# A change to a kernel

A Trainium2 kernel in raw Bass. Each change is traced through the code before it is run; then its result is given, and at the end why.

## The inputs

From the reference program:

~~~python
kernel_name = 'mk_xattn_ffn_d1_seqx_r2_4f4bd9'
~~~

The reference program's inputs, by name, type and shape:

~~~text
x: float32 [8, 512, 2048]
ctx_4096: float32 [8, 512, 2048]
L0_ffn_A_w: float32 [512, 2048]
L0_ffn_B_w: float32 [2048, 512]
L0_ffn_Wq_w: float32 [16, 2048]
L0_ffn_keys: float32 [64, 16]
~~~

## The kernel

This version passes the check below. Parts that the changes do not touch are left out, as marked.

~~~python
from contextlib import ExitStack
import numpy as np
import concourse.bass as bass
from concourse import mybir
F32 = mybir.dt.float32
F32R = mybir.dt.float32r
ALU = mybir.AluOpType
ACT = mybir.ActivationFunctionType
B, L, D = 8, 512, 2048
P = 128
CH = 512
GPB = D // CH
# ... lines 13 to 18 left out
NFFN, EXPERTS, RANK, RDIM, TOPE = 512, 64, 8, 16, 16
SCALING = 2.0
TOKENS = B * L
TT = TOKENS // P
KD = D // P
KN = NFFN // P
PARTS = 8
RING = 4
# ... lines 27 to 105 left out
def build_program(nc, x, ctx, a_w, b_w, wq_w, keys, tables, out):
    with ExitStack() as st:
# ... lines 108 to 115 left out
        def sem(name):
            return st.enter_context(nc.semaphore(name))
# ... lines 118 to 122 left out
        rstd2, shift2 = sb("rstd2", [P, 1]), sb("shift2", [P, 1])
# ... lines 124 to 149 left out
        rows = [sb(f"rows{n}", [P, D]) for n in range(2)]
        xin, cin = sb("xin", [P, D // 2]), sb("cin", [P, D // 2])
        a_in = under("a_in", [P, KD, NFFN])
        a_lo, a_hi = sb("a_lo", [P, KD, NFFN], F32R), sb("a_hi", [P, KD, NFFN], F32R)
        rows += [sb(f"rows{n}", [P, D]) for n in range(2, RING)]
        xn, xt = sb("xn", [P, D]), sb("xt", [P, 2, KD, P], F32R)
        xt_full = xn[:].rearrange("p (q m n) -> p q m n", q=4, n=P)
        wq, keys4, q_sb = sb("wq", [P, KD, 32]), sb("keys4", [P, EXPERTS]), sb("q_sb", [P, P])
# ... lines 158 to 161 left out
        zg = sb("zg", [P, NFFN])
        zt_hi, zt_lo = sb("zt_hi", [P, KN, P], F32R), sb("zt_lo", [P, KN, P], F32R)
        b_in = under("b_in", [P, 4, KN, 512])
        b_lo, b_hi = sb("b_lo", [P, 4, KN, 512], F32R), sb("b_hi", [P, 4, KN, 512], F32R)
        tp_ps = [ps(f"tp{n}", [P, 4, P]) for n in range(2)]
        z_ps, sc_ps, zt_ps = ps("z", [P, NFFN]), ps("score_sums", [P, 512]), ps("zt", [P, KN, P])
        out_ps = [ps(f"out{n}", [P, 512]) for n in range(2)]
        tp_ps.append(ps("tp2", [P, 4, P]))
        tp_ps.append(zt_ps)
        start_loaded = [sem(f"start_loaded{n}") for n in range(GPB)]
        tables_loaded, fwd_loaded, x0_half = sem("tables_loaded"), sem("fwd_loaded"), sem("x0_half")
        stat_loaded, stat_used = sem("stat_loaded"), sem("stat_used")
        stat_summed, near_done, norm_part = sem("stat_summed"), sem("near_done"), sem("norm_part")
        count_set, quarter_meant, quarter_used = sem("count_set"), sem("quarter_meant"), sem("quarter_used")
        norm_step, root_done, norm_ready = sem("norm_step"), sem("root_done"), sem("norm_ready")
        consts_set, off_summed, off_squared = sem("consts_set"), sem("off_summed"), sem("off_squared")
        x_loaded = [sem(f"x_loaded{n}") for n in range(2)]
        v_loaded, last_loaded, normed = sem("v_loaded"), sem("last_loaded"), sem("normed")
        v1_loaded = sem("v1_loaded")
        x_half, x_ready, v_half, v_ready = sem("x_half"), sem("x_ready"), sem("v_half"), sem("v_ready")
        evac_ready, evac_act, evac_dve, minus_done = sem("evac_ready"), sem("evac_act"), sem("evac_dve"), sem("minus_done")
        dc_scaled, dc_ready, dc_put = sem("dc_scaled"), sem("dc_ready"), sem("dc_put")
        w_copied, cyc_folded, edges_done = sem("w_copied"), sem("cyc_folded"), sem("edges_done")
        last_copied, z_part = sem("last_copied"), sem("z_part")
        half_set, norm2_step = sem("half_set"), sem("norm2_step")
        cin2_loaded, xin2_loaded = sem("cin2_loaded"), sem("xin2_loaded")
        pair_ready, prod_ready, add_done = sem("pair_ready"), sem("prod_ready"), sem("add_done")
        lag_ready, cos_copied, lag_folded, low_copied, corr_summed = (
            sem("lag_ready"), sem("cos_copied"), sem("lag_folded"), sem("low_copied"), sem("corr_summed"))
        topk_step = [sem(f"topk_step{t}") for t in range(CT)]
        exp_done, inv_done, picked = sem("exp_done"), sem("inv_done"), sem("picked")
        weighted, w_folded, first_folded = sem("weighted"), sem("w_folded"), sem("first_folded")
        even_copied, att_done, stored = sem("even_copied"), sem("att_done"), sem("stored")
        rows_loaded = [[sem(f"rows_loaded{n}_{h}") for h in range(2)] for n in range(RING)]
        small_loaded, xin_loaded, out_stored = sem("small_loaded"), sem("xin_loaded"), sem("out_stored")
        cin_loaded, c_added = sem("cin_loaded"), sem("c_added")
        part_loaded = [sem(f"part_loaded{n}") for n in range(PARTS)]
        part_hi, part_lo, pool_low = sem("part_hi"), sem("part_lo"), sem("pool_low")
# ... lines 200 to 205 stand in the diff
            sem("route_step"), sem("gate_exp"), sem("gate_step"), sem("gate_ready"))
        z_ready, zg_ready, zt_ready, zt_hi_done, zt_lo_done = (
            sem("z_ready"), sem("zg_ready"), sem("zt_ready"), sem("zt_hi_done"), sem("zt_lo_done"))
        out_ready, out_taken = sem("out_ready"), sem("out_taken")
        x_t = x.rearrange("b (j p) d -> b p j d", p=P)
        ctx_t = ctx.rearrange("b (j p) d -> b p j d", p=P)
        att_t = out.rearrange("b (j p) d -> b p j d", p=P)
        x_halves = x.rearrange("b l d -> (b l) d").rearrange("(h p) d -> h p d", p=P // 2)
        out_quarters, out_eighths = (out.rearrange("b l d -> (b l) d").rearrange("(h p) d -> h p d", p=P // n) for n in (4, 8))
        out_halves = out.rearrange("b l d -> (b l) d").rearrange("(h p) d -> h p d", p=P // 2)
        def at_tile(arr, t, pieces=2):
            return arr[bass.ds(pieces * t, pieces)].rearrange("h p d -> (h p) d")
        def quarter(r, off):
            return (3 + r + off) % GPB, (3 + r + off) // GPB
        def at_group(arr, k, r, off):
            q, later = quarter(r, off)
            return arr[bass.ds(k + later, 1), :, :, q * CH:(q + 1) * CH].rearrange("o p j c -> (o p) j c")
        def turned(l):
            return (pair_ps[:, 2, :], evac_ps[0][:], pair_ps[:, 3, :], evac_ps[1][:])[l]
        def turned_last(l):
            return (lag_ps[0][:], evac_ps[0][:], lag_ps[1][:], evac_ps[1][:])[l]
        def left_in(t):
            return evac_ps[t][:] if t < 2 else lag_ps[t - 2][:]
        def is_step(i, n):
            return isinstance(i, int) and i == n
        def evac_cyc(i, n):
            return n if is_step(i, 0) else 12 * i - 4 + n
        def evac_neg(i, n):
            return 4 + n if is_step(i, 0) else 12 * i + n
        def evac_wt(i, n):
# ... lines 236 to 255 left out
        LAST_ORDER = (1, 0, 3, 2)
        W_EDGES = 3
        CYC_FOLDS = 4
        def folded_of(g, t):
            return first_folded if g == GROUPS - 1 and t < 2 else w_folded
        NORM_OPS = LT
        NORM_PARTS = 1 + 2 * LT
        NORM_STEPS = LT + 1
        def steps(body):
            for i in range(GROUPS + 1):
                k, r = (i - 3) // GPB, (i - 3) % GPB
                body(k, r, i < GROUPS, i >= 1, i + 1 < GROUPS, k + 2 < B)
        def part_of(n, a, b):
            if n < 4:
                return a[:, 4 * n:4 * n + 4, :].rearrange("p m c -> p (m c)")
            return b[:, n - 4, :, :].rearrange("p m c -> p (m c)")
        HALVES = (slice(0, D // 2), slice(D // 2, D))
        cin2, xin2 = (p_f[:, 2 * n:2 * n + 2, :].rearrange("p t c -> p (t c)") for n in range(2))
        def partner(j):
            return j - j % RING + (j % RING ^ 1)
        def tile_count(k, j):
            return 16 * (k + j // RING + 1)
        def tp_at(t, q):
            return 4 * t + q
        def bank_of(t, q):
            return q % 2 if is_step(t, 0) else q
        def out_at(t, q):
            return 4 * t + q
        def z_bank(u):
            return out_ps[1] if is_step(u, 1) else z_ps
        def out_bank_of(u, q):
# ... lines 287 to 292 stand in the diff
            body(0, -1, 3, True, False, True)
            for r in range(RING):
                body(1 + r, 0, r, True, True, True)
            with eng.Fori(1, TT // RING - 1) as k:
                for r in range(RING):
                    body(RING * k + 1 + r, k, r, True, True, True)
            for r in range(RING):
                u = TT - RING + 1 + r
                body(u, TT // RING - 1, r, u < TT, True, u + 1 < TT)
        block = st.enter_context(nc.Block())
        @block.sync
        def _(sp):
            def load_x(k, r, off):
                sp.dma_start(xfs[(3 + r + off) % 2][:], at_group(x_t, k, r, off)).then_inc(x_loaded[(3 + r + off) % 2], 16)
            def load_v(k, r, off):
                sp.dma_start(vf[:], at_group(ctx_t, k, r, off)).then_inc(v_loaded, 16)
            def load_last(k, r, off):
                q, later = quarter(r, off)
                row = ctx[bass.ds(k + later, 1), LAST_ROW:LAST_ROW + 1, q * CH:(q + 1) * CH].rearrange("o p c -> (o p) c")
                sp.dma_start(v_last[:], row.broadcast_to((P, CH))).then_inc(last_loaded, 16)
            def load_stat(k, r, dst, signal):
                sp.dma_start(dst, x_t[bass.ds(k + 2, 1), :, :, r * CH:(r + 1) * CH]
                             .rearrange("o p j c -> (o p) j c")).then_inc(signal, 16)
            for q, buf in enumerate((e[:], pick[:], p_f[:], r_f[:, 4:8, :])):
                load_stat(-2, q, buf, start_loaded[q])
                if q == 1:
                    load_v(-1, 1, 0)
            sp.dma_start(fwd[:].rearrange("p n m -> p (n m)"), tables["fwd"]).then_inc(fwd_loaded, 16)
            sp.dma_start(ones[:], tables["ones"]).then_inc(fwd_loaded, 16)
            load_last(-1, 1, 0)
# ... lines 323 to 361 left out
            def load_rows(k, j, h):
                slot = j % RING
                sp.dma_start(rows[slot][:, HALVES[h]], at_tile(out_halves, RING * k + j)[:, HALVES[h]]).then_inc(rows_loaded[slot][h], 16)
# ... lines 365 to 377 left out
            def store_half(u, r, h):
                sp.wait_ge(out_taken, out_at(u - 1, 2 * h + 1) + 1)
                to = at_tile(out_eighths, u - 1, 8) if h == 0 else at_tile(out_quarters, u - 1, 4)
                sp.dma_start(to[:, HALVES[h]], rows[r][:, HALVES[h]]).then_inc(out_stored, 16)
            def store_last(r):
                to = at_tile(out_eighths, TT - 1, 8)
                for q in range(4):
                    sp.wait_ge(out_taken, out_at(TT - 1, q) + 1)
                    cols = slice(q * 512, (q + 1) * 512)
                    sp.dma_start(to[:, cols], rows[r][:, cols]).then_inc(out_stored, 16)
# ... lines 388 to 398 left out
                load_part(0)
                sp.wait_ge(evac_dve, 2 * i + 2)
                sp.wait_ge(dc_ready, i + 1)
                load_part(1)
                load_part(2)
                load_others(0, 0, 1)
                sp.wait_ge(prod_ready, prod_w(i, 3) + 1)
                sp.wait_ge(dc_put, i)
                load_part(3)
                load_others(0, 1, 0)
                sp.wait_ge(lag_ready, CT * GROUPS)
                sp.dma_start(cin2, at_tile(out_halves, partner(1))[:, HALVES[1]]).then_inc(cin2_loaded, 16)
                sp.dma_start(xin2, at_tile(x_halves, 1)[:, HALVES[1]]).then_inc(xin2_loaded, 16)
            def last_step(i):
                sp.wait_ge(evac_ready, evac_wt(i, 3) + 1)
                for h in range(2):
                    load_rows(0, 2, h)
                load_others(0, 2, 0)
                sp.wait_ge(prod_ready, prod_w(i, 1) + 1)
                for h in range(2):
                    load_rows(0, 3, h)
                sp.wait_ge(pair_ready, pair_w(i, 3) + 1)
                sp.dma_start(wq[:].rearrange("p m r -> p (m r)"), wq_w).then_inc(small_loaded, 16)
                sp.dma_start(keys4[:], keys).then_inc(small_loaded, 16)
                load_part(4)
                load_partner(0, 2, 1)
                sp.wait_ge(add_done, prod_w(i, 3) + 1)
                load_part(5)
                load_part(6)
                load_input(0, 2, 1)
# ... lines 429 to 438 stand in the diff
                    load_others(k, 4 + r, 0)
                if is_step(u, 1):
                    sp.wait_ge(stored, 16 * GROUPS)
                if is_step(u, TT):
                    store_last(r)
                elif b:
                    store_half(u, r, 0)
                    if later_tile(u + 1):
                        sp.wait_ge(out_stored, 16 * (2 * u - 1))
                        load_rows(k, 4 + r, 0)
                    store_half(u, r, 1)
            each_tile(sp, tile_step)
            sp.wait_ge(out_stored, 2 * 16 * (TT + 1))
        @block.tensor
        def _(pe):
            def split_mm(out, lhs_hi, lhs_lo, rhs_hi, rhs_lo, start, stop):
                nc.tensor.matmul(out, lhs_hi, rhs_hi, start=start, stop=False)
                nc.tensor.matmul(out, lhs_hi, rhs_lo, start=False, stop=False)
                return nc.tensor.matmul(out, lhs_lo, rhs_hi, start=False, stop=stop)
            def turn_tile(t, q):
                if q == 0:
                    pe.wait_ge(xn_ready, t + 1)
                n = tp_at(t, q)
                if is_step(t, 0):
                    if q >= 2:
                        pe.wait_ge(tp_lo, n - 1)
                elif is_step(t, 1):
                    if q == 2:
                        pe.wait_ge(att_done, GROUPS)
                elif q == 3:
                    pe.wait_ge(zt_hi_done, t - 1)
                    pe.wait_ge(zt_lo_done, t - 1)
                for m in range(4):
                    last = nc.tensor.transpose(tp_ps[bank_of(t, q)][:, m, :], xn[:, (4 * q + m) * P:(4 * q + m + 1) * P], ident[:])
                last.then_inc(tp_ready, 1)
# ... lines 474 to 486 left out
            def body(k, r, a, b, f, s):
# ... lines 488 to 579 left out
                def weights_spectrum(n):
# ... lines 581 to 593 left out
                    for part in (1, 0) if n == 0 and is_step(i, GROUPS) else (0, 1):
# ... lines 595 to 599 left out
                        to = pair_ps[:, 2 * (n % 2) + part, :]
                        if blk < 2:
                            last = nc.tensor.matmul(to, wts[:, 2 * blk + part, :], w_cyc[:, (blk + part) % 2 * 2 + part, :],
                                                    start=True, stop=True)
                        else:
                            for h in range(2):
                                last = nc.tensor.matmul(to, wts[:, 4 * blk - 4 + 2 * part + h, :],
# ... lines 607 to 677 left out
            def tile_step(u, k, r, a, b, f):
# ... lines 679 to 695 left out
                if a:
# ... lines 697 to 700 left out
                    for kt in range(KD):
# ... lines 702 to 707 left out
                                turn_tile(1, q)
                        if is_step(u, 1) and kt == 8:
                            for q in range(4):
                                queries(1, q)
                            pe.wait_ge(tp_lo, tp_at(1, 3) + 1)
                            turn_z()
                        if is_step(u, 0) and kt % 4 == 0:
                            pe.wait_ge(part_hi, kt // 4 + 1)
                            pe.wait_ge(part_lo, kt // 4 + 1)
                        if is_step(u, 0) and kt == 4:
                            score_experts()
                        last = split_mm(z_bank(u)[:], xt[:, 0, kt, :], xt[:, 1, kt, :], a_hi[:, kt, :], a_lo[:, kt, :],
                                        kt == 0, kt == KD - 1)
                        if is_step(u, 0) and kt in (3, 7, 11):
                            last.then_inc(z_part, 1)
                    last.then_inc(z_ready, 1)
                    if b:
                        score_experts()
                def out_bank(q):
                    if is_step(u, 1):
                        pe.wait_ge(part_hi, 4 + q + 1)
                        if q in (0, 2):
                            pe.wait_ge(pool_low, q // 2 + 1)
                        else:
                            pe.wait_ge(part_lo, 5 if q == 1 else 6)
                        if q == 3:
                            pe.wait_ge(zg_ready, 2)
                    if not (is_step(u, 1) and q != 2):
                        pe.wait_ge(out_taken, out_at(u - 1, q) - 1)
                    for m in range(KN):
# ... lines 738 to 748 stand in the diff
                        out_bank(q)
                        if is_step(u, TT - 1) and q == 1:
                            turn_z(TT)
            each_tile(pe, tile_step)
        @block.vector
        def _(dve):
            held = [0]
            def hold(sem_, value):
                dve.wait_ge(sem_, value)
                nc.vector.memset(pace[:, held[0] % 32:held[0] % 32 + 1], 0.0)
                held[0] += 1
            def statistics(src, q, n, tiles=range(LT)):
                for j in tiles:
                    op = nc.vector.bn_stats(bn_x[:, j, q, :], src[:, j, :])
                    if n is not None:
                        op.then_inc(stat_used, 1)
            def means(m):
                records = 6 * GPB if m == 0 else 6 * GPB - 3
                for j in range(LT):
                    nc.vector.bn_aggr(norm_x[0][:, j, :], bn_x[:, j, :, :].rearrange("p g s -> p (g s)")[:, 0:records]).then_inc(norm_step, 1)
            def later_sums(m):
                dve.wait_ge(stat_used, LT * GPB * m)
                dve.wait_ge(norm_ready, NORM_OPS * m)
                nc.vector.tensor_reduce(off_mean[:], sum_x[:], mybir.AxisListType.X, ALU.add).then_inc(off_summed, 1)
                nc.vector.tensor_reduce(norm_x[0][:, :, 0], sum_x[:, :, 0:GPB], mybir.AxisListType.X, ALU.add).then_inc(norm_step, 1)
            def later_variance(m):
                dve.wait_ge(off_squared, 2 * (m - 1))
                nc.vector.tensor_reduce(norm_x[0][:, :, 1], square_x[:], mybir.AxisListType.X, ALU.add).then_inc(norm_step, LT - 1)
            def first_normalizers():
                mv, y = norm_x
# ... lines 779 to 789 left out
                for n in range(2):
                    dve.wait_ge(normed, 2 * n + 2)
                    nc.vector.tensor_tensor(half_fold[:, n, :], xf[:, 2 * n, :], xf[:, 2 * n + 1, :], ALU.add)
                    nc.vector.tensor_tensor(half_fold[:, 2 + n, :], xf[:, 2 * n, :], xf[:, 2 * n + 1, :], ALU.subtract).then_inc(x_half if n else x0_half, 1)
                dve.wait_ge(x0_half, 1)
                dve.wait_ge(x_half, 1)
                nc.vector.tensor_tensor(xf[:, 0:2, :], half_fold[:, 0:4:2, :], half_fold[:, 1:4:2, :], ALU.add)
                nc.vector.tensor_tensor(xf[:, 2:4, :], half_fold[:, 0:4:2, :], half_fold[:, 1:4:2, :], ALU.subtract).then_inc(x_ready, 1)
            def invert(m):
                dve.wait_ge(root_done, 3 * m + 3)
                nc.vector.reciprocal(norm_x[1][:, :, 1], norm_x[1][:, :, 1]).then_inc(norm_step, 1)
            nc.vector.memset(pace[:], 0.0)
            for q, buf in enumerate((e[:], pick[:], p_f[:], r_f[:, 4:8, :])):
                dve.wait_ge(start_loaded[q], 16)
                statistics(buf, q, 0 if q == GPB - 1 else None)
            hold(stat_used, LT)
            means(0)
            invert(0)
            nc.vector.memset(bn_x[:, :, GPB - 1, 0:1], float(CH)).then_inc(count_set, 1)
            first_normalizers()
            first_fold()
            mean2, root2, near2 = norm_x[0][:, 0, :], norm_x[1][:, 0, 0:1], norm_x[1][:, 0, 1:2]
            bn_x2 = bn_x[:, 0, :, :]
            half2, minus2 = norm_x[1][:, 1, 0:1], norm_x[1][:, 1, 1:2]
            def part_low(n):
                dve.wait_ge(part_hi, n + 1)
                nc.vector.tensor_tensor(part_of(n, a_lo, b_lo), part_of(n, a_in, b_in), part_of(n, a_hi, b_hi).bitcast(F32),
                                        ALU.subtract).then_inc(part_lo, 1)
            def tile_low(t, q):
                dve.wait_ge(tp_hi, tp_at(t, q) + 1)
# ... lines 820 to 825 stand in the diff
                    nc.vector.bn_stats(bn_x2[:, q, :], rows[slot][:, q * 512:(q + 1) * 512]).then_inc(stat2_step, 1)
            def tile_mean(t):
                hold(stat2_step, 9 * t + 4)
                if not is_step(t, 0):
                    hold(norm2_ready, 2 * t)
                nc.vector.bn_aggr(mean2, bn_x2.rearrange("p g s -> p (g s)")).then_inc(stat2_step, 1)
                dve.wait_ge(stat2_step, 9 * t + 5)
                nc.vector.tensor_scalar(root2, mean2[:, 1:2], EPS, None, ALU.add).then_inc(stat2_step, 1)
                nc.vector.tensor_scalar(half2, mean2[:, 1:2], EPS, -0.5, ALU.add, ALU.mult).then_inc(stat2_step, 1)
                nc.vector.tensor_scalar(minus2, mean2[:, 0:1], -1.0, None, ALU.mult).then_inc(stat2_step, 1)
            def invert_root(t):
                dve.wait_ge(root2_done, t + 1)
                nc.vector.reciprocal(near2, near2).then_inc(stat2_step, 1)
            def body(k, r, a, b, f, s):
                i = 4 * k + 3 + r
                cur, before = (r + 1) % 2, r % 2
                def products(idx, pair, vs, cos_plus=0.0, sin_plus=0.0):
                    c_ps, s_ps = (pair_ps[:, 2 * pair + part, :].unsqueeze(1).broadcast_to((P, 2, CH)) for part in range(2))
                    slot = prod[:, pair, :, :]
                    if not (isinstance(idx, int) and idx < 2):
                        dve.wait_ge(add_done, idx - 1)
                    if cos_plus:
                        nc.vector.scalar_tensor_tensor(slot[:, 0:2, :], c_ps, cos_plus, vs[:, 0:2, :], ALU.add, ALU.mult)
                    else:
                        nc.vector.tensor_tensor(slot[:, 0:2, :], c_ps, vs[:, 0:2, :], ALU.mult)
                    if sin_plus:
                        op = nc.vector.scalar_tensor_tensor(slot[:, 2:4, :], s_ps, sin_plus, vs[:, 1:3, :], ALU.add, ALU.mult)
                    else:
                        op = nc.vector.tensor_tensor(slot[:, 2:4, :], s_ps, vs[:, 1:3, :], ALU.mult)
                    op.then_inc(prod_ready, 1)
# ... lines 856 to 1087 left out
            def tile_step(u, k, r, a, b, f):
# ... lines 1089 to 1115 left out
                def add_out(q):
                    cols = slice(q * 512, (q + 1) * 512)
                    dve.wait_ge(out_ready, out_at(u - 1, q) + 1)
                    nc.vector.scalar_tensor_tensor(rows[r][:, cols], out_bank_of(u, q)[:], SCALING, rows[r][:, cols],
                                                   ALU.mult, ALU.add).then_inc(out_taken, 1)
                def zt_low(t=u):
                    dve.wait_ge(zt_hi_done, t)
                    nc.vector.tensor_tensor(turned_z(t, 1), zt_ps[:], turned_z(t, 0).bitcast(F32), ALU.subtract).then_inc(zt_lo_done, 1)
                if is_step(u, 0):
                    route()
                    tile_low(1, 0)
                    half_statistics(2, 2, 0)
                    tile_low(1, 1)
                    half_statistics(2, 2, 1)
                    tile_low(1, 2)
                    tile_mean(2)
                    gate_z()
                    tile_low(1, 3)
                    invert_root(2)
                    return
                if is_step(u, 1):
                    zt_low()
                    part_low(5)
                    route()
                    part_low(7)
                    add_out(0)
                    tile_low(2, 0)
                    tile_low(2, 1)
                    gate_z()
                    add_out(1)
                    tile_low(2, 2)
                    tile_low(2, 3)
                    half_statistics(3, 3, 0)
                    add_out(2)
                    half_statistics(3, 3, 1)
                    tile_mean(3)
                    add_out(3)
                    invert_root(3)
# ... lines 1154 to 1159 stand in the diff
                    tile_low(u + 1, 0)
                    tile_low(u + 1, 1)
                add_out(0)
                if a:
                    gate_z()
                if f:
                    tile_low(u + 1, 2)
                if later_tile(u):
                    half_statistics(u + 2, (r + 3) % RING, 0)
                add_out(1)
                if f:
                    tile_low(u + 1, 3)
                if later_tile(u):
                    half_statistics(u + 2, (r + 3) % RING, 1)
                    tile_mean(u + 2)
                if is_step(u, TT - 1):
                    zt_low(TT)
                add_out(2)
                add_out(3)
                if later_tile(u):
                    invert_root(u + 2)
            each_tile(dve, tile_step)
        @block.scalar
        def _(act):
            def norm(k, r, off, tiles, src=None):
                for j in tiles:
                    t = slice(j, j + 1)
                    part = xfs[(3 + r + off) % 2][:, j, :]
                    nc.scalar.activation(part, part if src is None else src[:, j, :], ACT.Identity, bias=shift[:, t], scale=rstd[:, t]).then_inc(normed, 1)
            def norm_inputs(k, r, off):
# ... lines 1190 to 1192 left out
            def row_sums(g):
# ... lines 1194 to 1196 left out
                for j in range(LT):
                    nc.scalar.activation(stat_in[:, j, :], stat_in[:, j, :], ACT.Copy, scale=1.0 / D,
                                         accum_out=sum_x[:, j, g % GPB:g % GPB + 1]).then_inc(stat_summed, 1)
                if g % GPB == 0:
                    act.wait_ge(stat_summed, LT * (g + 1 - GPB))
                    nc.scalar.activation(sum_x[:, :, GPB], sum_x[:, :, 0], ACT.Copy, scale=-float(GPB)).then_inc(near_done, 1)
            def row_squares(g):
                act.wait_ge(stat_summed, LT * (g + 1 - GPB))
                act.wait_ge(near_done, g // GPB)
                for j in range(LT):
                    nc.scalar.activation(stat_in[:, j, :], stat_in[:, j, :], ACT.Square, bias=sum_x[:, j, GPB:GPB + 1], scale=float(D),
                                         accum_out=square_x[:, j, g % GPB:g % GPB + 1]).then_inc(stat_used, 1)
            def last_quarter():
                act.wait_ge(count_set, 1)
                act.wait_ge(stat_loaded, 64)
                for j in range(LT):
                    nc.scalar.activation(r_f[:, j, :], r_f[:, j, :], ACT.Copy, scale=1.0 / CH,
                                         accum_out=bn_x[:, j, GPB - 1, 1:2]).then_inc(quarter_meant, 1)
                act.wait_ge(quarter_meant, LT)
                nc.scalar.activation(minus_mean[:], bn_x[:, :, GPB - 1, 1], ACT.Copy, scale=-1.0).then_inc(quarter_meant, 1)
                act.wait_ge(quarter_meant, LT + 1)
                for j in range(LT):
                    nc.scalar.activation(r_f[:, j, :], r_f[:, j, :], ACT.Square, bias=minus_mean[:, j:j + 1], scale=float(CH),
                                         accum_out=bn_x[:, j, GPB - 1, 2:3]).then_inc(quarter_used, 1)
            def root(m):
                mv, y = norm_x
                act.wait_ge(norm_step, NORM_STEPS * m + LT)
                nc.scalar.activation(y[:, :, 0], mv[:, :, 1], ACT.Identity, bias=consts[:, 0:1],
                                     scale=-0.5 if m < 2 else -0.5 / D).then_inc(root_done, 1)
                nc.scalar.activation(mv[:, :, 0], mv[:, :, 0], ACT.Copy, scale=-1.0).then_inc(root_done, 1)
                act.wait_ge(root_done, 3 * m + 1)
                nc.scalar.activation(y[:, :, 1], y[:, :, 0], ACT.Sqrt, scale=-2.0).then_inc(root_done, 1)
            def off_squares(m):
                act.wait_ge(off_summed, m - 1)
                nc.scalar.activation(total_x[:, 0, :], off_mean[:], ACT.Square).then_inc(off_squared, 1)
                act.wait_ge(off_squared, 2 * m - 3)
                nc.scalar.activation(square_x[:, :, GPB], total_x[:, 0, :], ACT.Copy, scale=-float(D)).then_inc(off_squared, 1)
            def later_normalizers(m):
                mv, y = norm_x
                near, root = y[:, :, 0], y[:, :, 1]
                square, factor = total_x[:, 0, :], total_x[:, 1, :]
                act.wait_ge(norm_step, NORM_STEPS * (m + 1))
                nc.scalar.activation(square, root, ACT.Square).then_inc(norm_part, 1)
                act.wait_ge(norm_part, NORM_PARTS * (m - 1) + 1)
                for j in range(LT):
                    t = slice(j, j + 1)
                    nc.scalar.activation(factor[:, t], near[:, t], ACT.Identity, bias=consts[:, 1:2], scale=square[:, t]).then_inc(norm_part, 1)
                act.wait_ge(norm_part, NORM_PARTS * (m - 1) + 1 + LT)
                for j in range(LT):
                    t = slice(j, j + 1)
                    nc.scalar.activation(rstd[:, t], factor[:, t], ACT.Identity, scale=root[:, t]).then_inc(norm_part, 1)
                act.wait_ge(norm_part, NORM_PARTS * m)
                for j in range(LT):
                    t = slice(j, j + 1)
                    nc.scalar.activation(shift[:, t], mv[:, t, 0], ACT.Identity, scale=rstd[:, t]).then_inc(norm_ready, 1)
            def part_high(n):
                act.wait_ge(part_loaded[n], 16)
# ... lines 1254 to 1260 stand in the diff
            def tile_root(t):
                act.wait_ge(stat2_step, 9 * t + 6)
                nc.scalar.activation(norm_x[1][:, 0, 1:2], norm_x[1][:, 0, 0:1], ACT.Sqrt).then_inc(root2_done, 1)
            def tile_scale(t):
                near2, half2, minus2 = norm_x[1][:, 0, 1:2], norm_x[1][:, 1, 0:1], norm_x[1][:, 1, 1:2]
                square2, factor2 = norm_x[1][:, 2, 0:1], norm_x[1][:, 2, 1:2]
                if is_step(t, 0):
                    act.wait_ge(half_set, 1)
                act.wait_ge(stat2_step, 9 * t + 9)
                nc.scalar.activation(square2, near2, ACT.Identity, scale=near2).then_inc(norm2_step, 1)
                act.wait_ge(norm2_step, 2 * t + 1)
                nc.scalar.activation(factor2, square2, ACT.Identity, bias=one_half[:], scale=half2).then_inc(norm2_step, 1)
                act.wait_ge(norm2_step, 2 * t + 2)
                nc.scalar.activation(rstd2[:], near2, ACT.Identity, scale=factor2).then_inc(norm2_ready, 1)
                act.wait_ge(norm2_ready, 2 * t + 1)
                nc.scalar.activation(shift2[:], minus2, ACT.Identity, scale=rstd2[:]).then_inc(norm2_ready, 1)
            def norm_tile(t, slot):
                tile_scale(t)
# ... lines 1279 to 1286 stand in the diff
            act.wait_ge(norm_ready, NORM_OPS)
            norm(-1, 1, 0, range(LT), e)
            def body(k, r, a, b, f, s):
                i = 4 * k + 3 + r
                cur, before = (r + 1) % 2, r % 2
                def evac_from(bank, n, dst):
                    act.wait_ge(evac_ready, n + 1)
                    nc.scalar.activation(dst, evac_ps[bank][:], ACT.Copy).then_inc(evac_act, 1)
                def minus(dst, src, n):
                    act.wait_ge(evac_act, n)
                    nc.scalar.activation(dst, src, ACT.Copy, scale=-1.0).then_inc(minus_done, 1)
                def copy_even():
                    act.wait_ge(pair_ready, pair_out(i, 0) + 1)
                    if not is_step(i, 1):
                        act.wait_ge(stored, 16 * (i - 1))
                    nc.scalar.activation(att_sb[:, 2:4, :], pair_ps[:, 0:2, :], ACT.Copy).then_inc(even_copied, 1)
                def weigh(g, t):
                    act.wait_ge(inv_done, CT * g + t + 1)
                    act.wait_ge(picked, CT * g + t + 1)
                    nc.scalar.activation(e[:, t, :], e[:, t, :], ACT.Copy, scale=inv_sum[:, t:t + 1]).then_inc(weighted, 1)
                def edges(g, tiles):
                    for t in tiles:
                        act.wait_ge(weighted, CT * g + t + 1)
                        first, second, third, fourth = (e[:, t, n * P:n * P + 1] for n in range(4))
                        nc.scalar.activation(third, third, ACT.Identity, bias=first, scale=-1.0).then_inc(edges_done, 1)
                        nc.scalar.activation(pick[:, t, P:P + 1], second, ACT.Identity, bias=fourth).then_inc(edges_done, 1)
                        nc.scalar.activation(pick[:, t, 3 * P:3 * P + 1], fourth, ACT.Identity, bias=second, scale=-1.0).then_inc(edges_done, 1)
                def lag_copies(tiles):
                    for t in tiles:
                        act.wait_ge(lag_ready, CT * i + t + 1)
                        nc.scalar.activation(e[:, t, 0:2 * P], lag_ps[t % 2][:, 0:2 * P], ACT.Copy).then_inc(cos_copied, 1)
# ... lines 1318 to 1322 left out
                def big_exp(g, t):
                    act.wait_ge(topk_step[t], topk_at(g, 2))
                    nc.scalar.activation(e[:, t, :], e[:, t, :], ACT.Exp, bias=neg_max[:, t:t + 1]).then_inc(exp_done, 1)
                def top_exp(g, t):
                    act.wait_ge(topk_step[t], topk_at(g, 3))
                    nc.scalar.activation(exp_top[:, t, :], top[:, t, 0:TOPK], ACT.Exp, bias=neg_max[:, t:t + 1],
# ... lines 1329 to 1364 left out
                if a:
# ... lines 1366 to 1372 left out
                    nc.scalar.activation(lag_ps[0][0:1, :], v_last[0:1, :], ACT.Copy, scale=float(L)).then_inc(dc_scaled, 1)
# ... lines 1374 to 1453 left out
            def tile_step(u, k, r, a, b, f):
# ... lines 1455 to 1466 left out
                def exponentials():
# ... lines 1468 to 1470 left out
                    nc.scalar.activation(score_exp[:], scores[:], ACT.Exp, bias=best_neg[:]).then_inc(gate_exp, 1)
                    act.wait_ge(route_step, 5 * u + 4)
                    nc.scalar.activation(best_exp[:], best[:], ACT.Exp, bias=best_neg[:], accum_out=gate_sum[:]).then_inc(gate_exp, 1)
                if a:
                    copy_queries()
                if is_step(u, 0):
# ... lines 1477 to 1479 left out
                    for q in range(4):
# ... lines 1481 to 1485 left out
                        act.wait_ge(tp_ready, n + 1)
                        nc.scalar.activation(xt_full[:, q, :, :], tp_ps[q][:], ACT.Copy).then_inc(tp_full, 1)
# ... lines 1488 to 1518 left out
        def _(pool):
            def begin_fold_x(g):
                xf = xfs[g % 2]
                pool.wait_ge(normed, LT * g + LT)
                if isinstance(g, int) and g < 3:
# ... lines 1524 to 1546 left out
            def add_products(idx, slot, dst):
                pool.wait_ge(prod_ready, idx + 1)
                nc.gpsimd.tensor_tensor(dst, prod[:, slot, 0:2, :], prod[:, slot, 2:4, :], ALU.add).then_inc(add_done, 1)
# ... lines 1550 to 1562 left out
            def loads_at(t, h):
                return 16 * (2 * t + h + 1) if isinstance(t, int) and t < 2 else 16 * (2 * t + h)
            def add_partner(t, k, j, h):
                slot = j % RING
                half = rows[slot][:, HALVES[h]]
                second = is_step(t, 1) and h == 1
                first, other, op = (half, cin2 if second else cin[:], ALU.add if slot in (0, 3) else ALU.subtract)
                if slot == 1:
                    first, other = other, first
                pool.wait_ge(rows_loaded[slot][h], tile_count(k, j))
# ... lines 1573 to 1577 left out
            def add_input(t, k, j, h):
                half = rows[j % RING][:, HALVES[h]]
# ... lines 1580 to 1652 left out
                        add_products(prod_w(i, n), n % 2, r_f[:, 2 * blk:2 * blk + 2, :])
                        if n == (1 if is_step(i, 1) else 0) and f:
                            middle_fold_v(i + 1)
                        if n == 1 and is_step(i, GROUPS):
                            add_partner(2, 0, 2, 0)
                        if n == 2 and f:
                            third_fold_v(i + 1)
                if is_step(i, GROUPS - 1):
                    add_half(0, 0, 0, 1)
                if is_step(i, GROUPS):
                    add_input(2, 0, 2, 0)
                    add_half(2, 0, 2, 1)
                if f and not is_step(i, 0):
                    end_fold_v(i + 1)
            steps(body)
            def tile_step(u, k, r, a, b, f):
                def pool_part_low(n):
                    pool.wait_ge(part_hi, n + 1)
                    nc.gpsimd.tensor_tensor(part_of(n, a_lo, b_lo), part_of(n, a_in, b_in), part_of(n, a_hi, b_hi).bitcast(F32),
                                            ALU.subtract).then_inc(pool_low, 1)
                if is_step(u, 0):
                    pool_part_low(4)
                if later_tile(u) and not is_step(u, 0):
                    for h in range(2):
                        add_half(u + 2, k, 3 + r, h)
                        if is_step(u, 1) and h == 0:
                            pool_part_low(6)
            each_tile(pool, tile_step)
_INS = ["x", "ctx_4096", "L0_ffn_A_w", "L0_ffn_B_w", "L0_ffn_Wq_w", "L0_ffn_keys"]
def laid_out(name, a):
# ... lines 1683 to 1694 stand in the diff
    return tall.reshape(P, EXPERTS)
def kernel(**inputs):
    import numpy as _np
    import concourse.bacc as _bacc
    from concourse import mybir as _mybir
    from concourse.bass_utils import run_bass_kernel_spmd as _run
    nc = _bacc.Bacc("TRN2", target_bir_lowering=False, num_devices=1)
    arrays, args, tabs = {}, [], {}
    for name in _INS:
        a = _np.ascontiguousarray(laid_out(name, _np.asarray(inputs[name])))
        arrays[f"in_{name}_dram"] = a
        args.append(nc.dram_tensor(f"in_{name}_dram", a.shape, _mybir.dt.from_np(a.dtype), kind="ExternalInput").ap())
    for name, a in transform_tables().items():
        arrays[f"table_{name}_dram"] = a
        tabs[name] = nc.dram_tensor(f"table_{name}_dram", a.shape, _mybir.dt.float32, kind="ExternalInput").ap()
    out = nc.dram_tensor("out_0_dram", (B, L, D), _mybir.dt.float32, kind="ExternalOutput").ap()
    build_program(nc, *args, tabs, out)
    r = _run(nc, [arrays], core_ids=[0])
    return _np.ascontiguousarray(r.results[0]["out_0_dram"][:, _np.argsort(ROWS), :])
~~~

## The check

Each version is built for the chip and then run in the instruction-level simulator with its race detector on. The run must end, and the outputs must be finite and agree with the reference within bounds. A version can fail by a data race, a semaphore race, a deadlock, NaN or inf, wrong values, a read of memory that it has not written, or a refusal by the build. The simulator fills memory that was never written with NaN and refuses most reads of bytes that still belong to an earlier tile.

## Change 1, to the kernel above

~~~diff
--- before.py
+++ after.py
@@ -200,6 +200,10 @@
         x2_added, stat2_step, root2_done, norm2_ready = (
             sem("x2_added"), sem("stat2_step"), sem("root2_done"), sem("norm2_ready"))
         xn_ready, tp_ready = sem("xn_ready"), sem("tp_ready")
+        xn_half = sem("xn_half")
+        turn_stored = [sem(f"turn_stored{h}") for h in range(2)]
+        turn_loaded = [sem(f"turn_loaded{h}") for h in range(2)]
+        turn_rows = nc.dram_tensor("turn_rows", (2, P, D // 2), F32, kind="Internal").ap()
         tp_hi, tp_lo, tp_full = sem("tp_hi"), sem("tp_lo"), sem("tp_full")
         q_ready, q_copied, sc_ready, sc_copied = sem("q_ready"), sem("q_copied"), sem("sc_ready"), sem("sc_copied")
         route_step, gate_exp, gate_step, gate_ready = (
@@ -287,6 +291,10 @@
             return z_ps if is_step(u, 1) and q == 1 else out_ps[q % 2]
         def turned_z(u, low):
             return xt[:, low, 0:KN, :] if is_step(u, TT) else (zt_lo if low else zt_hi)[:]
+        FIRST_SPREAD = 3
+        SPREAD = P // 4
+        def spread(t):
+            return not (isinstance(t, int) and t < FIRST_SPREAD)
         def later_tile(u):
             return not (isinstance(u, int) and u + 2 >= TT)
         def each_tile(eng, body):
@@ -429,10 +437,25 @@
                 sp.wait_ge(pair_ready, pair_out(i, 1) + 1)
                 load_part(7)
             steps(body)
+            def store_turn(t, h):
+                sp.wait_ge(xn_half, 2 * (t - FIRST_SPREAD) + h + 1)
+                sp.dma_start(turn_rows[h], xn[:, h * (D // 2):(h + 1) * (D // 2)]).then_inc(turn_stored[h], 16)
+            def load_turn(t, h):
+                sp.wait_ge(turn_stored[h], 16 * (t - FIRST_SPREAD + 1))
+                from_rows = turn_rows[h].rearrange("(c j) (b f) -> b j c f", c=4, b=4)
+                to = xn[:, h * (D // 2):(h + 1) * (D // 2)].rearrange("p (c f) -> p c f", c=4)
+                for b in range(4):
+                    sp.dma_start(to[SPREAD * b:SPREAD * (b + 1)], from_rows[b]).then_inc(turn_loaded[h], 16)
             def tile_step(u, k, r, a, b, f):
+                if f and spread(u + 1):
+                    for h in range(2):
+                        store_turn(u + 1, h)
                 if later_tile(u) and not (isinstance(u, int) and u < 2):
                     sp.wait_ge(out_stored, 16 * (2 * u - 2))
                     load_rows(k, 3 + r, 1)
+                if f and spread(u + 1):
+                    for h in range(2):
+                        load_turn(u + 1, h)
                 if later_tile(u) and b:
                     load_others(k, 3 + r, 1)
                 if later_tile(u + 1):
@@ -738,11 +761,11 @@
                         last = split_mm(out_bank_of(u, q)[:], turned_z(u, 0)[:, m, :], turned_z(u, 1)[:, m, :],
                                         b_hi[:, q, m, :], b_lo[:, q, m, :], m == 0, m == KN - 1)
                     last.then_inc(out_ready, 1)
-                if f and not is_step(u, 0):
+                if f and not (is_step(u, 0) or spread(u + 1)):
                     for q in range(4):
                         turn_tile(u + 1, q)
                 if b:
-                    if not f:
+                    if not f or spread(u + 1):
                         pe.wait_ge(zt_hi_done, u)
                         pe.wait_ge(zt_lo_done, u)
                     for q in range(4):
@@ -820,6 +843,14 @@
                 part = slice(4 * q, 4 * q + 4)
                 nc.vector.tensor_tensor(xt[:, 1, part, :], tp_ps[bank_of(t, q)][:], xt[:, 0, part, :].bitcast(F32),
                                         ALU.subtract).then_inc(tp_lo, 1)
+            def turn_spread(t, q):
+                h, g = q // 2, q % 2
+                if g == 0:
+                    dve.wait_ge(turn_loaded[h], 64 * (t - FIRST_SPREAD + 1))
+                if q == 3:
+                    dve.wait_ge(zt_lo_done, t - 1)
+                by_block = xn[:].rearrange("p (h c g m i) -> p h g m c i", h=2, c=4, g=2, m=4)[:, h, g]
+                nc.vector.transpose(tp_ps[q][:].rearrange("p m (c j) -> p m c j", c=4), by_block).then_inc(tp_ready, 1)
             def half_statistics(t, slot, h):
                 dve.wait_ge(x2_added, 2 * t + h + 1)
                 for q in (2 * h, 2 * h + 1):
@@ -1154,6 +1185,9 @@
                     return
                 if not is_step(u, TT):
                     zt_low()
+                if f and spread(u + 1):
+                    for q in range(4):
+                        turn_spread(u + 1, q)
                 if a:
                     route()
                 if f:
@@ -1254,7 +1288,7 @@
                 nc.scalar.activation(part_of(n, a_hi, b_hi), part_of(n, a_in, b_in), ACT.Copy).then_inc(part_hi, 1)
             def tile_high(t, q):
                 n = tp_at(t, q)
-                act.wait_ge(tp_ready, n + 1)
+                act.wait_ge(tp_ready, n + 2 - q % 2 if spread(t) else n + 1)
                 nc.scalar.activation(xt_full[:, q, :, :], tp_ps[bank_of(t, q)][:], ACT.Copy).then_inc(tp_full, 1)
                 act.wait_ge(tp_full, n + 1)
                 nc.scalar.activation(xt[:, 0, 4 * q:4 * q + 4, :], xt_full[:, q, :, :], ACT.Copy).then_inc(tp_hi, 1)
@@ -1279,8 +1313,15 @@
                 norm_rows(t, slot)
             def norm_rows(t, slot):
                 act.wait_ge(norm2_ready, 2 * t + 2)
-                nc.scalar.activation(xn[:], rows[slot][:], ACT.Identity, bias=shift2[:],
-                                     scale=rstd2[:]).then_inc(xn_ready, 1)
+                if spread(t):
+                    for h in range(2):
+                        nc.scalar.activation(xn[:].rearrange("p (h b f) -> p h b f", h=2, b=4)[:, h],
+                                             rows[slot][:].rearrange("p (b h f) -> p h b f", h=2, b=4)[:, h],
+                                             ACT.Identity, bias=shift2[:], scale=rstd2[:]).then_inc(xn_half, 1)
+                else:
+                    nc.scalar.activation(xn[:].rearrange("p (k b i) -> p b k i", b=4, k=KD),
+                                         rows[slot][:].rearrange("p (b k i) -> p b k i", b=4, k=KD),
+                                         ACT.Identity, bias=shift2[:], scale=rstd2[:]).then_inc(xn_ready, 1)
             act.wait_ge(consts_set, 2)
             nc.scalar.activation(inv_sum[:, 0:1], consts[:, 1:2], ACT.Sqrt)
             root(0)
@@ -1683,12 +1724,12 @@
     if name in _INS[:2]:
         return a[:, ROWS, :]
     if name == "L0_ffn_A_w":
-        return a.reshape(NFFN, 4, 4, P).transpose(1, 3, 2, 0).reshape(4, P, D)
+        return a.reshape(NFFN, 4, 4, 4, P // 4).transpose(2, 1, 4, 3, 0).reshape(4, P, D)
     if name == "L0_ffn_B_w":
         return a.reshape(4, 512, KN, P).transpose(0, 3, 2, 1).reshape(4, P, D)
     if name == "L0_ffn_Wq_w":
         wide = np.zeros((P, KD, 32), a.dtype)
-        wide[:, :, :RDIM] = a.reshape(RDIM, KD, P).transpose(2, 1, 0)
+        wide[:, :, :RDIM] = a.reshape(RDIM, 4, KD, P // 4).transpose(1, 3, 2, 0).reshape(P, KD, RDIM)
         return wide.reshape(P, KD * 32)
     tall = np.zeros((4, 32, EXPERTS), a.dtype)
     tall[:, :RDIM] = a.T
~~~

### Trace

1. Hunks in order.
- Semaphores: `xn_half`, two `turn_stored`, two `turn_loaded`, and the DRAM scratch `turn_rows` (2, 128, 1024).
- Helpers: `FIRST_SPREAD = 3`, `SPREAD = 32`, `spread(t)`.
- SP: `store_turn` and `load_turn`, placed early in `tile_step`.
- PE: `turn_tile(u + 1, q)` is dropped where `spread(u + 1)`; the zt waits are added before `out_bank`.
- DVE: `turn_spread` writes `tp_ps[q]` and increments `tp_ready`, between `zt_low()` and `route()`.
- ACT: `tile_high` waits for a pair on spread tiles; `norm_rows` permutes columns.
- Host: A and Wq rows are permuted.

2. Column order, unspread tiles. `xn` viewed `(k b i)` takes `rows` viewed `(b k i)`, so column 128k+32b+i holds feature 512b+32k+i. A PE transpose of block k puts that feature on partition 32b+i. A's `reshape(NFFN, 4, 4, 4, 32).transpose(2, 1, 4, 3, 0)` gives part n, partition 32b+i, m, from feature 512b+128n+32m+i. With kt=4n+m this is 512b+32kt+i. Wq's `reshape(RDIM, 4, KD, 32).transpose(1, 3, 2, 0)` gives the same. All three agree.

3. Column order, spread tiles. ACT writes xn column 1024h+256b+f from feature 512b+256h+f. `from_rows` takes row 32c+j, column 256b+f, to partition 32b+j, column 1024h+256c+f. `by_block` splits f into 128g+32m+i. A 32×32 transpose within partition quadrant b then yields partition 32b+i, m, column 32c+j, which is token 32c+j and feature 512b+256h+128g+32m+i. With q=2h+g that is 512b+32(4q+m)+i, matching step 2. Four loads (b=0..3) fill all 128 partitions, and c=0..3 fill the half. No value is lost.

4. Operand legality. The Trainium skill's VectorE page gives a DVE transpose as independent 32×32 blocks, which is the use here. The output is fp32, a legal 4-byte write to PSUM, and there is one SBUF input. Both APs have three free dims, innermost 32, in order m, c. The skill does not say whether the builder takes such a shape in one transpose; nothing printed forbids it. Each bank is 4×128×4 = 2048 bytes. The DMA sides are [32, 4, 256] each with contiguous 1 KiB runs. The ACT views have at most three free dims.

5. First spread trip, u=2, t=3. `spread(3)` is true; u=1 gives t=2, so PE still turns tile 2. ACT raises `xn_half` to 1 and 2; SP waits for 2·0+0+1=1, then 2. Each store adds 16 to its own `turn_stored[h]`; the load waits for 16. Four loads add 64; DVE waits for 64. Middle trip t=10: xn_half 15 and 16, stored 128, loaded 512. Last, u=30, t=31: 57 and 58, stored 464, loaded 1856. At u=31 `f` is false, so nothing is unmatched. Each DMA wait is for the full count of everything issued, so partial counts cannot meet it.

6. Does `load_turn` overwrite xn while the store still reads it? `sp.wait_ge(turn_stored[h], ...)` requires the completed store of that half; the other half is disjoint. Does the next store overwrite `turn_rows` under an earlier load? Load complete leads to DVE's wait, `tp_ready`, ACT's `tile_high`, the next `xn_half`, then the store. Ordered by completion at each link.

7. `xt_full` aliases xn: `tile_high(t, 0)` writes columns 0..511, yet `turn_spread` q=0 and q=1 both read all of half 0. The wait is n+2−q%2: q=0 gives 4t+2, q=1 gives 4t+2, q=2 and q=3 give 4t+4. Both readers of a half are finished first. A plain n+1 would have raced; this line prevents it.

8. `tp_ready` changes its incrementer from PE to DVE. PE gives 12 for tiles 0 to 2. Can DVE's thirteenth arrive earlier? It follows `turn_loaded`, hence `xn_half` for tile 3, hence ACT's earlier `tile_high(2, 3)`, which waited for 12. The increments are ordered.

9. Reuse of `tp_ps[q]`. ACT's reads of tile u precede `tp_hi`, which DVE awaited in `tile_low(u, q)`. DVE's own reads in `tile_low(u, q)` come before its write, and its wait for `turn_loaded` covers them: that follows `xn_half`, hence ACT's `tile_scale(u + 1)`, hence `invert_root(u + 1)`, which DVE issues after those reads. Bank 3 is `zt_ps`: at step u, `zt_low()` waits `zt_hi_done` u, so PE's write and ACT's read are over; then `zt_lo_done` t−1=u is satisfied by that op. PE's following `turn_z` into the bank has to follow `tile_low(u + 1, 3)`; its steady-state wait is left out, and that need predates the change.

10. Waits leaving with PE's `turn_tile`: `xn_ready`, and `zt_hi_done`/`zt_lo_done` at t−1=u. The last two are restored by `if not f or spread(u + 1)` with value u. `xn_ready` now stops at 3, and its printed waiter needs at most t+1=3 for t=2.

11. Does `tile_high(u + 1)` overwrite xt while PE's z(u) reads it? Formerly `tp_ready` followed z(u) on PE; now it comes from DVE, before `route()`. The protection must come from a wait on ACT or from its order: for one, `exponentials` waits on route results, and `route` needs `score_experts()`, issued after z(u). MATMULs complete in program order, so an ACT that runs score copies and exponentials before `tile_high` is safe. `tile_low` follows `route()` on DVE, so xt's low half is covered outright. ACT's steady sequence is among lines left out, so the high half cannot be closed from print; no printed line shows a failure.

12. Deadlock? DVE at step u holds `route()` until tile u+1 is normalised, stored and loaded. The statistics for u+1 finish in DVE step u−1 (`half_statistics(u + 2)`, `invert_root(u + 2)`; for tile 3, in the u=1 branch). SP's store is first in step u, and rows of tile u+1 were loaded in earlier steps, so SP does not hold its own producer. A cycle would need ACT to run `exponentials(u)` before `norm_tile(u + 1)`; that order is left out too. Queries read `xt_full`'s tile, and `copy_queries()` stands first under `if a`, which leaves room for an early norm. PE's z(u) and scores do not wait on the new path.

13. Scratch and semaphores: roughly 116 listed or printed names plus 5 stays below the 256 on the core, of which some are reserved. No SBUF is added.

14. Weighing: the mapping, counts, aliasing and bank reuse close on printed lines. The riskiest new access is `tile_high` writing `xt_full` over the half still being transposed, closed by `n + 2 - q % 2`. What remains is ACT's hidden order, where a race on xt would be the first failure, then a hang. The forecast is that the version passes.

Verdict before the run: it passes the check (chance of passing: 73 in 100).

### Result

The version passed the check. It also gave the right result on a Trainium2 chip.

## Why change 1 passed

A near version failed with a data race:

~~~text
RaceCondition: Single-core race (core 0)
READ(zt_hi) without proper synchronization with prior op WRITE(zt_hi) which is Activation instruction #2095, but this READ is only synchronized with Activation instructions through #2088.
Prior Instruction I-16146 : ACT Activation wait:S[out_ready]>=4 out=[dt.float32r@zt_hi_set:[[512, 128], [1, 512]]] in=[dt.float32@zt_set:[[512, 128], [1, 512]], 0, 1, 0] func=ActivationFunctionType.Copy  update:S[zt_hi_done]++1
[cut]
~~~

From that version to this one:

~~~diff
--- before.py
+++ after.py
@@ -766,5 +766,5 @@
                         turn_tile(u + 1, q)
                 if b:
-                    if not f:
+                    if not f or spread(u + 1):
                         pe.wait_ge(zt_hi_done, u)
                         pe.wait_ge(zt_lo_done, u)
@@ -848,4 +848,6 @@
                 if g == 0:
                     dve.wait_ge(turn_loaded[h], 64 * (t - FIRST_SPREAD + 1))
+                if q == 3:
+                    dve.wait_ge(zt_lo_done, t - 1)
                 by_block = xn[:].rearrange("p (h c g m i) -> p h g m c i", h=2, c=4, g=2, m=4)[:, h, g]
                 nc.vector.transpose(tp_ps[q][:].rearrange("p m (c j) -> p m c j", c=4), by_block).then_inc(tp_ready, 1)
~~~

The easiest thing to break was PE's read of `zt_hi`. For a spread tile the change drops `turn_tile(u + 1, q)` from PE. For later tiles that function held, at `q == 3`, `pe.wait_ge(zt_hi_done, t - 1)` and the `zt_lo_done` wait; with t = u + 1 both are at value u. They also protected the `split_mm` calls in `out_bank`, which read `turned_z(u, 0)` and `turned_z(u, 1)`. That is what kept the kernel before the change safe.

The near version left the condition at `if not f:`. With `f` true and `spread(u + 1)` true, neither wait was made. The message fits: `READ(zt_hi)` was synchronized with Activation only through #2088, while the write was #2095, the ACT copy that updates `zt_hi_done`. The reader is not named; of the printed readers of `zt_hi`, DVE's `zt_low` makes its own wait on `zt_hi_done`, which leaves a PE matmul in `out_bank`.

This version's `if not f or spread(u + 1):` restores both waits at u. The rule is from the code and the message: a consumer on another engine needs a wait that covers the producer's completion.

The second difference, `dve.wait_ge(zt_lo_done, t - 1)` before `turn_spread` writes `tp_ps[3]`, which is `zt_ps`, orders that write after DVE's own read in `zt_low()`. The race in the printed message is on `zt_hi`, not on that bank; no run that omits this wait alone is shown.

The trace in hindsight. Step 10 decided it: it listed the waits that left with `turn_tile` and found two restored at u. No step's conclusion is false; in step 7 the calls for q=0 and q=1 read all of half 0 only between them, since each takes one `g`, and the pair wait is needed all the same. Recounted: tile 31 gives `xn_half` 57 and 58, stores 464, loads 1856; `n + 2 - q % 2` gives 4t+2 twice, then 4t+4 twice.

Step 14 ranked `tile_high` over `xt_full` as the riskiest access, whereas the near run broke at `zt_hi`.

Steps 11 and 12 rested on ACT's left-out order, and the end of step 9 on PE's left-out `turn_z` wait. The simulator pass settles that no race or deadlock was found there, and that the build takes the transpose of step 4. The chip run separately gave the right result.

To carry over. When a block that carries waits is removed from one engine's queue, list each wait with its value and find every later read on that queue that relied on it; here the transposes' `zt_hi_done` and `zt_lo_done` waits also guarded the matmuls in `out_bank`.
